# A change to a kernel

A Trainium2 kernel in raw Bass. Each change is traced through the code before it is run; then its result is given, and at the end why.

## The inputs

From the reference program:

~~~python
kernel_name = 'mk_prb_d1_jaxref_r2_a3d7d2'
~~~

The reference program's inputs, by name, type and shape:

~~~text
L0_attn_x: float32 [4, 2048, 512]
L0_attn_g: float32 [512]
L0_attn_Wqkv: float32 [512, 1536]
L0_attn_Wo: float32 [512, 512]
L0_ffn_wg: float32 [512, 128]
L0_ffn_we: float32 [128, 512, 512]
~~~

## The kernel

This version passes the check below. Parts that the changes do not touch are left out, as marked.

~~~python
from contextlib import ExitStack
import concourse.bass as bass
from concourse import mybir
F32 = mybir.dt.float32
F32R = mybir.dt.float32r
BF16 = mybir.dt.bfloat16
I32 = mybir.dt.int32
U32 = mybir.dt.uint32
I8 = mybir.dt.int8
ALU = mybir.AluOpType
ACT = mybir.ActivationFunctionType
AX = mybir.AxisListType
P = 128
NUM_HEADS = 16
LN_EPS = 1e-5
RMS_EPS = 1e-6
GATE_EPS = 1.1920929e-07
MASKED = -3.0e38
def wait(eng, sem, value):
    if isinstance(value, int) and value <= 0:
        return
    eng.wait_ge(sem, value)
class Chain:
    def __init__(self, eng, sem, base):
        self.eng, self.sem, self.base, self.n = eng, sem, base, 0
    def did(self, ins):
        ins.then_inc(self.sem, 1)
        self.n += 1
    def settle(self):
        self.eng.wait_ge(self.sem, self.base + self.n)
def repeated(eng, count, body):
    body(0)
    with eng.Fori(1, count - 1) as i:
        body(i)
    body(count - 1)
def is_last(i, count):
    return isinstance(i, int) and i == count - 1
def is_first(i):
    return isinstance(i, int) and i == 0
def telephone_moe(nc, x, g, wqkv, wo, wg, we, out):
    B, S, D = x.shape
    T = B * S
    E = wg.shape[1]
    CAP = P
    KT = D // P
    H, DH = NUM_HEADS, D // NUM_HEADS
    SCALE = float(DH) ** -0.5
    NT = T // P
    TB = 4
    NB = NT // TB
    EB = 4
    NE = E // EB
    NP = NT // 2
    GRP = H // 4
    PER_SEQ = S // P // TB
# ... lines 56 to 58 left out
    xa_rows = nc.dram_tensor("xa_rows", [T, D], F32, kind="Internal")
    xpx_rows = nc.dram_tensor("xpx_rows", [T, D], F32, kind="Internal")
    yb_rows = nc.dram_tensor("yb_rows", [E * CAP, D], F32, kind="Internal")
    ctx = ExitStack()
    early = ExitStack()
    with ctx:
        def sb(name, shape, dt=F32, where=ctx):
            return where.enter_context(nc.sbuf_tensor(name, shape, dt))
        def sem(name):
            return ctx.enter_context(nc.semaphore(name))
        def sems(name, n):
            return [sem(f"{name}{k}") for k in range(n)]
        wqkv_hi = sb("wqkv_hi", [P, KT, 3 * D], F32R)
        wqkv_lo = sb("wqkv_lo", [P, KT, 3 * D], F32R)
        wo_hi = sb("wo_hi", [P, KT, D], F32R)
        wo_lo = sb("wo_lo", [P, KT, D], F32R)
        ident = sb("ident", [P, P])
        above = sb("above", [P, 4, P], I8)
# ... lines 77 to 79 left out
        slot2 = sb("slot2", [P, NT], I32)
        w1 = sb("w1", [P, NT])
        w2 = sb("w2", [P, NT])
        def early_sb(name, shape, dt=F32):
            return sb(name, shape, dt, early)
        tri = early_sb("tri", [P, P], BF16)
        ones = early_sb("ones", [P, P], BF16)
        zeros = early_sb("zeros", [P, 2 * P], BF16)
        iota_row = early_sb("iota_row", [P, P])
        tile_no = early_sb("tile_no", [P, NT])
        lane = early_sb("lane", [P, 1])
        gvec = early_sb("gvec", [P, KT])
        wgate = early_sb("wgate", [P, KT, E])
        raw = early_sb("raw", [P, 2, KT * D])
        x1 = early_sb("x1", [P, TB, D])
        xa1 = early_sb("xa1", [P, TB, D])
        xp1 = early_sb("xp1", [P, TB, D])
        xT1 = early_sb("xT1", [P, 2, KT, P])
        bn6 = early_sb("bn6", [P, TB, 6])
        mv = early_sb("mv", [P, TB, 2])
        ve = early_sb("ve", [P, TB])
        root = early_sb("root", [P, TB])
        rstd = early_sb("rstd", [P, TB])
# ... lines 103 to 114 left out
        e2 = early_sb("e2", [P, NT])
        loc1 = early_sb("loc1", [P, NT])
        rank2 = early_sb("rank2", [P, NT])
        base2 = early_sb("base2", [P, NT])
        loc2 = early_sb("loc2", [P, NT])
        loc4 = early_sb("loc4", [P, 2, TB])
        logit_now = early_sb("logit_now", [P, TB, E])
        mask = early_sb("mask", [P, TB, 2 * E], BF16)
        before = early_sb("before", [P, TB, 2 * E], BF16)
        place = early_sb("place", [P, TB, 2 * CAP], BF16)
        junk = early_sb("junk", [P, 4, P])
        junk2 = early_sb("junk2", [P, 4, P])
        nbias = early_sb("nbias", [P, TB])
        rplus = early_sb("rplus", [P, TB])
        nbias_x = early_sb("nbias_x", [P, TB])
        junk_z = early_sb("junk_z", [P, 2, P])
        count1 = early_sb("count1", [P, E])
        ids_hi = early_sb("ids_hi", [P, CAP])
        ids = early_sb("ids", [P, CAP])
        idx_all = early_sb("idx_all", [P, E], I32)
        zsum = early_sb("zsum", [P, NT])
        nmax = early_sb("nmax", [P, NT])
        ga = early_sb("ga", [P, NT])
        gb = early_sb("gb", [P, NT])
        gc = early_sb("gc", [P, NT])
        wexp = early_sb("wexp", [P, EB, KT, D])
        idx_now = early_sb("idx_now", [P, EB], I32)
        rows = early_sb("rows", [P, EB, D])
        rowsT, ysb = xT1, x1
        early.close()
        q_stack = sb("q_stack", [P, 2, H, 2 * P], F32R)
        k_stack = sb("k_stack", [P, 2, H, 2 * P], F32R)
        kq_hi = sb("kq_hi", [P, 2, GRP, 2 * P], F32R)
        kq_lo = sb("kq_lo", [P, 2, GRP, 2 * P], F32R)
        xT_hi = sb("xT_hi", [P, KT, 2 * P], F32R)
        xT_lo = sb("xT_lo", [P, KT, 2 * P], F32R)
        v_sb = sb("v_sb", [P, 4, D])
        v_change = sb("v_change", [P, 2, D])
        xa3 = sb("xa3", [P, 2, 2, D])
# ... lines 154 to 166 left out
        banks = [ctx.enter_context(nc.psum_tensor(f"bank{k}", [P, 512], F32)) for k in range(8)]
        t_ps, logit_ps, pos_ps, table_ps, y_ps = banks[0:2], banks[2:4], banks[4:6], banks[6], banks[2:4]
        score_ps = [[banks[0], banks[1]], [banks[2], banks[3]]]
        pT_ps, o_ps, unit_ps = banks[4], banks[5], banks[6:8]
        const_made = sem("const_made")
        gvec_in, wgate_in, raw_in = sem("gvec_in"), sem("wgate_in"), sems("raw_in", 2)
        weights_split, raw_scaled, raw_rounded = sem("weights_split"), sem("raw_scaled"), sem("raw_rounded")
        x_in = sems("x_in", TB)
        stat_step, route_step, late_step = sem("stat_step"), sem("route_step"), sem("late_step")
        root_wanted, root_made = sem("root_wanted"), sem("root_made")
        factors_made, xa_made, xpx_made = sem("factors_made"), sem("xa_made"), sem("xpx_made")
        xa_out, xpx_out = sems("xa_out", TB), sems("xpx_out", TB)
        t_done, xT_made = sem("t_done"), sem("xT_made")
        logits_done, logits_kept, logits_ranked = sem("logits_done"), sem("logits_kept"), sem("logits_ranked")
        mask_made, pos_done, pos_read = sem("mask_made"), sem("pos_done"), sem("pos_read")
        place_made, table_done = sem("place_made"), sem("table_done")
        count_done, place2_made, table2_done = sem("count_done"), sem("place2_made"), sem("table2_done")
        ids_made, idsT_done, idx_made = sem("ids_made"), sem("idsT_done"), sem("idx_made")
        nmax_made, z_made, gate_exp = sem("nmax_made"), sem("z_made"), sem("gate_exp")
        wexp_in, rows_in, ysb_out = sems("wexp_in", EB), sems("rows_in", EB), sems("ysb_out", EB)
        idx_copied, rowsT_done, rowsT_made = sem("idx_copied"), sem("rowsT_done"), sem("rowsT_made")
        y_done, y_copied, routing_made = sem("y_done"), sem("y_copied"), sem("routing_made")
        xa3_in, acc_in, acc_out = sems("xa3_in", 2), sems("acc_in", 4), sems("acc_out", 4)
        y1_in, y2_in, slot_copied = sems("y1_in", 2), sems("y2_in", 2), sem("slot_copied")
        init3 = sem("init3")
        xT_tr, xT_hi_made, xT_split = sem("xT_tr"), sem("xT_hi_made"), sem("xT_split")
# ... lines 193 to 202 left out
        def strided(ap, k):
            return ap.rearrange("p (c k) -> p k c", k=KT)[:, k, :]
        CONSTS = 11
        STACKED, STACK_DMAS = 3, 12
        KP = STACKED * DH
        def apart(ins):
            return ins.wait_op(const_made, CONSTS, "sem-ge")
        def experts_done(eng):
            eng.wait_ge(routing_made, 1)
            for b in range(EB):
                eng.wait_ge(ysb_out[b], 16 * NE)
        @block.sync
        def _(sp):
            def load_x(n, j):
                sp.dma_start(x1[:, j, :], x_rows[bass.ds(n * P, P), :]).then_inc(x_in[j], 16)
            for j in range(TB):
                load_x(j, j)
            sp.dma_start(wgate[:, :, :], wg.rearrange("(p k) e -> p k e", k=KT)).then_inc(wgate_in, 16)
            sp.dma_start(gvec[:, :], g.rearrange("(p k) -> p k", k=KT)).then_inc(gvec_in, 16)
            def load_expert(e, b):
                sp.dma_start(wexp[:, b, :, :], we[bass.ds(e, 1), :, :].rearrange("e (p k) f -> p (e k) f", k=KT)).then_inc(wexp_in[b], 16)
            for b in range(EB):
                load_expert(b, b)
            def norm_body(i):
                for j in range(TB):
                    n = i * TB + j
                    wait(sp, xa_made, n + 1)
                    sp.dma_start(xa_rows[bass.ds(n * P, P), :], xa1[:, j, :]).then_inc(xa_out[j], 16)
                    wait(sp, xpx_made, n + 1)
                    sp.dma_start(xpx_rows[bass.ds(n * P, P), :], xp1[:, j, :]).then_inc(xpx_out[j], 16)
                    if not is_last(i, NB):
                        load_x(n + TB, j)
            repeated(sp, NB, norm_body)
            def expert_loads(i):
                for b in range(EB):
                    n = i * EB + b
                    wait(sp, y_done, n + 1)
                    load_expert(n + EB, b)
# ... lines 241 to 243 left out
            def load_xa3(pair, h):
                sp.dma_start(xa3[:, h, :, :], xa_rows[bass.ds(pair * 2 * P, 2 * P), :].rearrange("(a p) d -> p a d", p=P)).then_inc(xa3_in[h], 16)
            def load_acc(n, slot):
                sp.dma_start(acc[:, slot, :], xpx_rows[bass.ds(n * P, P), :]).then_inc(acc_in[slot], 16)
            def stack(dst, src, done, h):
                for r in range(STACKED):
                    for q in range(4):
                        sp.dma_start(dst[32 * r:32 * r + 32, h, 4 * q:4 * q + 4, :].bitcast(F32),
                                     src[r][32 * q:32 * q + 32, :, :].bitcast(F32)).then_inc(done, 16)
            K_PARTS = [kq_hi[:, 0], kq_lo[:, 0], kq_hi[:, 0]]
            Q_PARTS = [kq_hi[:, 1], kq_hi[:, 1], kq_lo[:, 1]]
            def stack_pair(pair, h):
                wait(sp, kq_split, pair * 8 + 4)
                wait(sp, score_done, (pair - 1) * 8 + 4)
                stack(k_stack, K_PARTS, k_stacked, h)
                wait(sp, kq_split, pair * 8 + 8)
                stack(q_stack, Q_PARTS, q_stacked, h)
            def store(n, slot):
                wait(sp, fin_done, n * 2 + 2)
                sp.dma_start(out_rows[bass.ds(n * P, P), :], acc[:, slot, :]).then_inc(acc_out[slot], 16)
            load_xa3(0, 0)
            load_xa3(1, 1)
# ... lines 266 to 268 left out
            def pair_body(i, h):
# ... lines 270 to 274 left out
                for n, slot in ((pair * 2 + 1, (2 * h + 1) % 4), (pair * 2 + 2, (2 * h + 2) % 4)):
# ... lines 276 to 279 left out
                    load_acc(n, slot)
                if not (last and h == 1):
                    stack_pair(pair + 1, 1 - h)
                if not (is_first(i) and h == 0):
                    store(pair * 2 - 1, (2 * h - 1) % 4)
                store(pair * 2, 2 * h)
            def body(i):
                for h in range(2):
                    pair_body(i, h)
            repeated(sp, NB, body)
            store(NT - 1, 3)
            for k in range(4):
                sp.wait_ge(acc_out[k], 16 * NB)
        @block.gpsimd
        def _(pool):
            gp = nc.gpsimd
            gp.memset(ident[:, :], 0.0).then_inc(const_made, 1)
            gp.memset(tri[:, :], 1.0).then_inc(const_made, 1)
            gp.memset(ones[:, :], 1.0).then_inc(const_made, 1)
            gp.memset(zeros[:, :], 0.0).then_inc(const_made, 1)
            gp.memset(keep_prev[:, :], 1.0).then_inc(const_made, 1)
            gp.iota(iota_row[:, :], [[1, P]], base=0, channel_multiplier=0, allow_small_or_imprecise_dtypes=True).then_inc(const_made, 1)
            gp.iota(tile_no[:, :], [[1, NT]], base=0, channel_multiplier=0, allow_small_or_imprecise_dtypes=True).then_inc(const_made, 1)
            gp.iota(lane[:, :], [[1, 1]], base=0, channel_multiplier=1, allow_small_or_imprecise_dtypes=True).then_inc(const_made, 1)
            gp.memset(prev_cap[:, :], -MASKED).then_inc(const_made, 1)
            gp.memset(above[:, :, :], 1).then_inc(const_made, 1)
            gp.memset(before[:, 0, :], 0.0).then_inc(const_made, 1)
            pool.wait_ge(const_made, CONSTS)
            gp.affine_select(out=ident[:, :], in_=ident[:, :], compare_op=ALU.not_equal, fill=1.0, base=0,
                             pattern=[[-1, P]], channel_multiplier=1).then_inc(const_made, 1)
            gp.affine_select(out=tri[:, :], in_=tri[:, :], compare_op=ALU.is_gt, fill=0.0, base=0,
                             pattern=[[1, P]], channel_multiplier=-1).then_inc(const_made, 1)
            gp.affine_select(out=keep_prev[:, :], in_=keep_prev[:, :], compare_op=ALU.is_gt, fill=0.0, base=0,
                             pattern=[[0, 4], [-1, P]], channel_multiplier=1).then_inc(const_made, 1)
            gp.affine_select(out=above[:, :, :], in_=above[:, :, :], compare_op=ALU.is_gt, fill=0.0, base=0,
                             pattern=[[0, 4], [1, P]], channel_multiplier=-1).then_inc(const_made, 1)
            for b in range(B):
                gp.memset(prev_cap[:, b * PER_SEQ:b * PER_SEQ + 1], MASKED).then_inc(const_made, 1)
            def load_raw(c):
                if c < KT:
                    pool.dma_start(raw[:, c % 2, 0:3 * D], wqkv.rearrange("(p k) n -> p k n", k=KT)[:, c, :]).then_inc(raw_in[c % 2], 16)
                else:
                    pool.dma_start(raw[:, c % 2, :].rearrange("p (k n) -> p k n", k=KT), wo.rearrange("(k p) n -> p k n", p=P)).then_inc(raw_in[c % 2], 16)
            def split_raw(c):
                pool.wait_ge(raw_in[c % 2], 16 * (c // 2 + 1))
                if c < KT:
                    part, hi, lo = raw[:, c % 2, 0:3 * D], wqkv_hi[:, c, :], wqkv_lo[:, c, :]
                    gp.tensor_scalar(part, part, gvec[:, c:c + 1], None, ALU.mult).then_inc(raw_scaled, 1)
                    pool.wait_ge(raw_scaled, c + 1)
                else:
                    part, hi, lo = raw[:, c % 2, :], wo_hi[:, :, :].rearrange("p k n -> p (k n)"), wo_lo[:, :, :].rearrange("p k n -> p (k n)")
                gp.tensor_copy(hi, part).then_inc(raw_rounded, 1)
                pool.wait_ge(raw_rounded, c + 1)
                gp.tensor_tensor(lo, part, hi.bitcast(F32), ALU.subtract).then_inc(weights_split, 1)
                pool.wait_ge(weights_split, c + 1)
            pool.wait_ge(gvec_in, 16)
            load_raw(0)
            load_raw(1)
            def norm_body(i):
                wait(pool, factors_made, i + 1)
                for j in range(TB):
                    wait(pool, xpx_out[j], i * 16)
                    apart(gp.tensor_scalar(xp1[:, j, :], x1[:, j, :], rplus[:, j:j + 1], nbias_x[:, j:j + 1],
                                           ALU.mult, ALU.add)).then_inc(xpx_made, 1)
            repeated(pool, NB, norm_body)
            for c in range(KT + 1):
                split_raw(c)
                if c + 2 <= KT:
                    load_raw(c + 2)
            for j in range(TB):
                pool.wait_ge(xa_out[j], 16 * NB)
            pool.wait_ge(idx_made, 1)
            def expert_body(i):
                for b in range(EB):
                    n = i * EB + b
                    wait(pool, rows_in[b], i * 16)
                    wait(pool, rowsT_done, n + 1 - EB)
                    gp.tensor_copy(idx_now[:, b:b + 1], idx_all[:, bass.ds(n, 1)]).then_inc(idx_copied, 1)
                    wait(pool, idx_copied, n + 1)
                    apart(gp.indirect_dma_start(rows[:, b, :], None, xa_rows[:, :],
                                          bass.IndirectOffsetOnAxis(ap=idx_now[:, b:b + 1], axis=0))).then_inc(rows_in[b], 16)
            repeated(pool, NE, expert_body)
            experts_done(pool)
            gp.memset(v_sb[:, 3, :], 0.0).then_inc(init3, 1)
            gp.memset(k_stack[:, 1, :, :].bitcast(F32), 0.0).then_inc(init3, 1)
            def scale_probs(step, s):
                wait(pool, rsum_made, step + 1)
                part = probs[:, s % 2, :].rearrange("p (h c) -> p h c", h=4)
                gp.tensor_tensor(part, part, rsum[:, s % 2, :].unsqueeze(2).to_broadcast([P, 4, P]), ALU.mult).then_inc(probs_scaled, 1)
            def mask_probs(step, s):
                wait(pool, pT_copied, step + 1)
                gp.tensor_tensor(pT_prev[:, s % 2, :], pT_all[:, s % 2, :], keep_prev[:, :], ALU.mult).then_inc(pT_made, 1)
            def change_values(n, j):
                wait(pool, v_made, n * 2 + 2)
                wait(pool, pv_done, n * 4 - 4)
                gp.tensor_tensor(v_change[:, j % 2, :], v_sb[:, (j - 1) % 4, :], v_sb[:, j, :], ALU.subtract).then_inc(v_changed, 1)
            scale_probs(0, 0)
            change_values(0, 0)
            def gather_body(i):
                for j in range(TB):
                    n, a = i * TB + j, j % 2
                    wait(pool, comb_step, (n - 1) * 2)
                    gp.tensor_copy(slot_now[:, a, 0:1], slot1[:, bass.ds(n, 1)]).then_inc(slot_copied, 1)
                    gp.tensor_copy(slot_now[:, a, 1:2], slot2[:, bass.ds(n, 1)]).then_inc(slot_copied, 1)
                    wait(pool, slot_copied, n * 2 + 2)
                    apart(gp.indirect_dma_start(y1[:, a, :], None, yb_rows[:, :],
                                          bass.IndirectOffsetOnAxis(ap=slot_now[:, a, 0:1], axis=0))).then_inc(y1_in[a], 16)
                    apart(gp.indirect_dma_start(y2[:, a, :], None, yb_rows[:, :],
                                          bass.IndirectOffsetOnAxis(ap=slot_now[:, a, 1:2], axis=0))).then_inc(y2_in[a], 16)
                    for grp in range(4):
                        if not (is_last(i, NB) and j == TB - 1 and grp == 3):
# ... lines 391 to 395 left out
        SCHEDULE = [
# ... lines 397 to 405 left out
        AHEAD = [0, 0, 0, 0, 2, 0, 0, 0]
        READ_EARLY = [1, 1, 1, 1, 0, 0, 0, 1]
        UNITS = [u for step in SCHEDULE for u in step]
        PROJECTION = ([(u, -2) for u in UNITS if u[0] == "xT"] + [(u, -1) for u in UNITS if u[0] in ("kq", "v")]
                      + [(u, -1) for u in UNITS if u[0] == "xT"])
        assert len(UNITS) == 18
        def unit_exists(unit, i, h):
            kind, a, _ = unit
            if kind == "xT":
                return not is_last(i, NB)
            if kind in ("kq", "v"):
                return not (is_last(i, NB) and h == 1)
            return not (a == 1 and is_first(i) and h == 0)
        def unit_index(unit, pair):
            kind, a, c = unit
            if kind == "xT":
                return pair * 2 + 4 + a
            if kind == "v":
                return pair * 4 + 4 + 2 * a + c
            if kind == "kq":
                return pair * 8 + 8 + 4 * a + c
            n = pair * 2 - 1 if a == 1 else pair * 2
            return n * 2 + c
        CONSUMED = {"xT": xT_split, "kq": kq_split, "v": v_made, "wo": fin_done}
        @block.tensor
        def _(pe):
            mm = nc.tensor.matmul
            pe.wait_ge(const_made, CONSTS + 4)
            pe.wait_ge(wgate_in, 16)
            mm(table_ps[:, 0:2 * CAP], zeros[:, 0:P], zeros[:, :], start=True, stop=True)
            def transposes(i, j):
                n = i * TB + j
                wait(pe, xa_made, n + 1)
                wait(pe, xT_made, n - 1)
                for k in range(KT):
                    ins = nc.tensor.transpose(t_ps[j % 2][:, k * P:(k + 1) * P], strided(xa1[:, j, :], k), ident[:, :])
                ins.then_inc(t_done, 1)
            def logits(i, j):
                n = i * TB + j
                wait(pe, xT_made, n + 1)
                wait(pe, logits_kept, n - 1)
                for k in range(KT):
                    ins = mm(logit_ps[j % 2][:, 0:E], xT1[:, j % 2, k, :], wgate[:, k, :], start=(k == 0), stop=(k == KT - 1))
                ins.then_inc(logits_done, 1)
            def positions(i, j):
                n = i * TB + j
                wait(pe, mask_made, n + 1)
                wait(pe, pos_read, n - 1)
                mm(pos_ps[j % 2][:, 0:2 * E], tri[:, :], mask[:, j, :], start=True, stop=False)
                mm(pos_ps[j % 2][:, 0:2 * E], ones[:, :], before[:, j, :], start=False, stop=True).then_inc(pos_done, 1)
            def table(sem_ready, sem_done, first_col, i, j):
                wait(pe, sem_ready, i * TB + j + 1)
                mm(table_ps[:, 0:2 * CAP], mask[:, j, first_col:first_col + E], place[:, j, :], start=False, stop=True,
                   skip_group_check=True).then_inc(sem_done, 1)
            def front(i, between):
                transposes(i, 0)
                transposes(i, 1)
                logits(i, 0)
                between(0)
                transposes(i, 2)
                between(1)
                logits(i, 1)
                between(2)
                transposes(i, 3)
                between(3)
                logits(i, 2)
                logits(i, 3)
            front(0, lambda j: None)
            def norm_body(i):
                if is_last(i, NB):
                    for j in range(TB):
                        positions(i, j)
                else:
                    front(i + 1, lambda j: positions(i, j))
                for j in range(TB):
                    table(place_made, table_done, 0, i, j)
            repeated(pe, NB, norm_body)
            mm(pos_ps[0][:, 0:2 * E], ones[:, :], before[:, 0, :], start=True, stop=True).then_inc(count_done, 1)
            def second_body(i):
                for j in range(TB):
                    table(place2_made, table2_done, E, i, j)
            repeated(pe, NB, second_body)
            pe.wait_ge(ids_made, 1)
            nc.tensor.transpose(pos_ps[1][:, 0:P], ids[:, :], ident[:, :]).then_inc(idsT_done, 1)
            def rows_transposed(n, b, i):
                wait(pe, rows_in[b], i * 16 + 16)
                wait(pe, rowsT_made, n - 1)
                for k in range(KT):
                    ins = nc.tensor.transpose(t_ps[b % 2][:, k * P:(k + 1) * P], strided(rows[:, b, :], k), ident[:, :])
                ins.then_inc(rowsT_done, 1)
            def expert_product(n, b, i):
                wait(pe, rowsT_made, n + 1)
                wait(pe, wexp_in[b], i * 16 + 16)
                wait(pe, y_copied, n - 1)
                for k in range(KT):
                    ins = mm(y_ps[b % 2][:, :], rowsT[:, b % 2, k, :], wexp[:, b, k, :], start=(k == 0), stop=(k == KT - 1))
                ins.then_inc(y_done, 1)
            rows_transposed(0, 0, 0)
            def expert_body(i):
                for b in range(EB):
                    n = i * EB + b
                    if not (is_last(i, NE) and b == EB - 1):
                        rows_transposed(n + 1, (b + 1) % EB, i + (b + 1) // EB)
                    expert_product(n, b, i)
# ... lines 510 to 512 left out
            def half(u):
                return unit_ps[u % 2][:, 0:256]
            def split_product(dst, left_hi, left_lo, right_hi, right_lo, done):
                for k in range(KT):
                    for p, (a, b) in enumerate(((left_hi, right_hi), (left_hi, right_lo), (left_lo, right_hi))):
                        ins = mm(dst, a(k), b(k), start=(k == 0 and p == 0), stop=(k == KT - 1 and p == 2))
                ins.then_inc(done, 1)
# ... lines 520 to 580 left out
            def probs_transposed(i, h, s):
                step = (i * 2 + h) * 8 + s
                wait(pe, probs_scaled, step + 1)
                wait(pe, pT_copied, step)
                for hh in range(4):
                    ins = nc.tensor.transpose(pT_ps[:, hh * P:(hh + 1) * P], probs[:, s % 2, hh * P:(hh + 1) * P], ident[:, :])
                ins.then_inc(pT_done, 1)
            held = [None, None]
            def run_units(units, pair, h, i):
                for u, unit in units:
                    if not unit_exists(unit, i, h):
                        continue
                    if held[u % 2] is not None:
                        wait(pe, *held[u % 2])
                    run_unit(unit, u, pair, h)
                    held[u % 2] = (CONSUMED[unit[0]], unit_index(unit, pair) + 1)
# ... lines 597 to 627 left out
        def _(act):
            sc = nc.scalar
            def roots(i):
                for r in range(2):
                    wait(act, root_wanted, i * 2 + r + 1)
                    sc.activation(root[:, :], ve[:, :], ACT.Sqrt).then_inc(root_made, 1)
            def norms(i, js):
                for j in js:
                    n = i * TB + j
                    wait(act, xa_out[j], i * 16)
                    wait(act, t_done, n + 1 - TB)
                    sc.activation(xa1[:, j, :], x1[:, j, :], ACT.Identity, bias=nbias[:, j:j + 1], scale=comb[:, j:j + 1]).then_inc(xa_made, 1)
            def front(i):
                for j in range(TB):
                    n = i * TB + j
                    wait(act, t_done, n + 1)
                    wait(act, logits_done, n - 1)
                    sc.activation(xT1[:, j % 2, :, :], t_ps[j % 2][:, :], ACT.Copy).then_inc(xT_made, 1)
                    if j + 2 < TB:
                        norms(i, range(j + 2, j + 3))
                    if j:
                        keep(i, j - 1)
                keep(i, TB - 1)
            def keep(i, j):
                n = i * TB + j
                wait(act, logits_done, n + 1)
                sc.activation(logit_all[:, bass.ds(n, 1), :], logit_ps[j % 2][:, 0:E], ACT.Copy)
                wait(act, logits_ranked, n + 1 - TB)
                sc.activation(logit_now[:, j, :], logit_ps[j % 2][:, 0:E], ACT.Copy).then_inc(logits_kept, 1)
            def tiles(i):
                roots(i)
                wait(act, factors_made, i + 1)
                norms(i, range(2))
                front(i)
            tiles(0)
            def norm_body(i):
                if not is_last(i, NB):
                    tiles(i + 1)
# ... lines 666 to 668 left out
            def sums(i):
                for j in range(TB):
                    n = i * TB + j
                    if j >= 2:
                        wait(act, z_made, n - 1)
                    elif not is_first(i):
                        wait(act, z_made, n - 1)
                    sc.activation(junk_z[:, j % 2, :], logit_all[:, bass.ds(n, 1), :], ACT.Exp, bias=nmax[:, bass.ds(n, 1)],
                                  scale=ir2[:, bass.ds(n, 1)], accum_out=zsum[:, bass.ds(n, 1)]).then_inc(z_made, 1)
            repeated(act, NB, sums)
            sc.activation(gb[:, :], ga[:, :], ACT.Exp).then_inc(gate_exp, 1)
            def expert_body(i):
                for b in range(EB):
                    n = i * EB + b
                    wait(act, y_done, n + 1)
                    wait(act, ysb_out[b], i * 16)
                    sc.activation(ysb[:, b, :], y_ps[b % 2][:, :], ACT.Copy).then_inc(y_copied, 1)
                    wait(act, y_copied, n + 1)
                    act.dma_start(yb_rows[bass.ds(n * P, P), :], ysb[:, b, :]).then_inc(ysb_out[b], 16)
            repeated(act, NE, expert_body)
            experts_done(act)
            def half(u):
                return unit_ps[u % 2][:, 0:256]
# ... lines 692 to 707 left out
            def copy_pT(i, h, s):
                step = (i * 2 + h) * 8 + s
                wait(act, pT_done, step + 1)
                wait(act, pv_done, step - 1)
                sc.activation(pT_all[:, s % 2, :], pT_ps[:, :], ACT.Copy).then_inc(pT_copied, 1)
            def read_o(n):
                wait(act, pv_done, n * 4 + 4)
                wait(act, h_done, n * 2)
                sc.activation(oT_hi[:, :, :], o_ps[:, :], ACT.Copy).then_inc(oT_hi_made, 1)
            h_now = [0]
            def v_slot(pair, a):
                return 2 * (1 - h_now[0]) + a
            def exps(i, h, s):
                if s >= 8:
                    i, h, s = (i, 1, s - 8) if h == 0 else (i + 1, 0, s - 8)
                step = (i * 2 + h) * 8 + s
                wait(act, nmx_made, step + 1)
                wait(act, pT_done, step - 1)
                for hh in range(4):
                    ins = sc.activation(probs[:, s % 2, hh * P:(hh + 1) * P], score_ps[s % 2][1][:, hh * P:(hh + 1) * P], ACT.Exp,
                                        bias=nmx[:, s % 2, hh:hh + 1], scale=SCALE,
                                        accum_out=psum_row[:, s % 2, hh:hh + 1])
                ins.then_inc(probs_made, 1)
# ... lines 731 to 763 left out
        def _(dve):
            ve_ = nc.vector
            STATS, ROUTE = 22, 24
            def newton(chain, y, v):
                chain.settle()
                chain.did(ve_.scalar_tensor_tensor(tmp4[:, :], y[:, :], -0.5, y[:, :], ALU.mult, ALU.mult))
                chain.settle()
                chain.did(ve_.tensor_tensor(tmp4[:, :], tmp4[:, :], v[:, :], ALU.mult))
                chain.settle()
                chain.did(ve_.scalar_tensor_tensor(y[:, :], tmp4[:, :], 1.5, y[:, :], ALU.add, ALU.mult))
            def stats(i):
# ... lines 775 to 781 left out
                chain.settle()
                ve_.tensor_scalar(ve[:, :], mv[:, :, 1], LN_EPS, None, ALU.add).then_inc(root_wanted, 1)
                wait(dve, root_made, i * 2 + 1)
                chain.did(ve_.reciprocal(rstd[:, :], root[:, :]))
# ... lines 786 to 790 left out
                chain.settle()
                ve_.tensor_scalar(ve[:, :], ms[:, :], RMS_EPS, None, ALU.add).then_inc(root_wanted, 1)
                wait(dve, root_made, i * 2 + 2)
                chain.did(ve_.reciprocal(r2[:, :], root[:, :]))
# ... lines 795 to 806 left out
            def onehots(chain, i, j, col, value, dst):
                return ve_.tensor_scalar(dst, iota_row[:, :], value, None, ALU.is_equal)
            def route(i):
                chain = Chain(dve, route_step, i * ROUTE)
                now = bass.ds(i * TB, TB)
                for j in range(TB):
                    wait(dve, logits_kept, i * TB + j + 1)
                    chain.did(apart(ve_.max(top8[:, j, :], logit_now[:, j, :])))
                chain.settle()
                for j in range(TB):
                    apart(ve_.max_index(idx8[:, j, :], top8[:, j, :], logit_now[:, j, :])).then_inc(logits_ranked, 1)
                wait(dve, logits_ranked, (i + 1) * TB)
                for c, (keep_e, keep_l) in enumerate(((e1, l1), (e2, l2))):
                    chain.did(ve_.tensor_copy(e12[:, c, :], idx8[:, :, c]))
                    chain.did(ve_.tensor_copy(keep_e[:, now], idx8[:, :, c]))
                    chain.did(ve_.tensor_copy(keep_l[:, now], top8[:, :, c]))
                chain.settle()
                for j in range(TB):
                    n = i * TB + j
                    wait(dve, table_done, n + 1 - TB)
                    for c in range(2):
                        chain.did(ve_.tensor_scalar(mask[:, j, c * E:(c + 1) * E], iota_row[:, :], e12[:, c, j:j + 1], None, ALU.is_equal))
                    if j == TB - 1:
                        wait(dve, mask_made, i * TB + j)
                        wait(dve, pos_done, i * TB + 1)
                    chain.settle()
                    if j:
                        wait(dve, mask_made, n)
                    elif not is_first(i):
                        wait(dve, mask_made, i * TB)
                    ve_.tensor_tensor(before[:, (j + 1) % TB, :], before[:, j, :], mask[:, j, :], ALU.add).then_inc(mask_made, 1)
                for j in range(TB):
                    n = i * TB + j
                    wait(dve, pos_done, n + 1)
                    chain.did(ve_.scalar_tensor_tensor(junk[:, j, :], pos_ps[j % 2][:, 0:E], 1.0, mask[:, j, 0:E], ALU.mult, ALU.mult,
                                                       accum_out=loc4[:, 0, j:j + 1]))
                    ve_.scalar_tensor_tensor(junk2[:, j, :], pos_ps[j % 2][:, E:2 * E], 1.0, mask[:, j, E:2 * E], ALU.mult, ALU.mult,
                                             accum_out=loc4[:, 1, j:j + 1]).then_inc(pos_read, 1)
                wait(dve, pos_read, (i + 1) * TB)
                chain.settle()
                for j in range(TB):
                    n = i * TB + j
                    ve_.tensor_scalar(place[:, j, 0:CAP], iota_row[:, :], loc4[:, 0, j:j + 1], lane[:, :], ALU.is_equal, ALU.mult)
                    ve_.tensor_scalar(place[:, j, CAP:2 * CAP], iota_row[:, :], loc4[:, 0, j:j + 1], tile_no[:, bass.ds(n, 1)],
                                      ALU.is_equal, ALU.mult).then_inc(place_made, 1)
                chain.did(ve_.tensor_copy(loc1[:, now], loc4[:, 0, :]))
                chain.did(ve_.tensor_copy(rank2[:, now], loc4[:, 1, :]))
                wait(dve, place_made, (i + 1) * TB)
                chain.settle()
                assert chain.n == ROUTE, chain.n
            dve.wait_ge(const_made, CONSTS + 4 + B)
            stats(0)
            def norm_body(i):
                if not is_last(i, NB):
                    stats(i + 1)
                route(i)
            repeated(dve, NB, norm_body)
            dve.wait_ge(count_done, 1)
            late = Chain(dve, late_step, 0)
            late.did(ve_.tensor_copy(count1[:, :], pos_ps[0][:, 0:E]))
            late.did(ve_.tensor_tensor(gc[:, :], l2[:, :], l1[:, :], ALU.subtract))
            ve_.scalar_tensor_tensor(nmax[:, :], l1[:, :], -1.0, ir2[:, :], ALU.mult, ALU.mult).then_inc(nmax_made, 1)
            late.settle()
            ve_.tensor_tensor(ga[:, :], gc[:, :], ir2[:, :], ALU.mult).then_inc(nmax_made, 1)
            BASE = late.n
            def second_places(i):
                chain = Chain(dve, late_step, i * 3 * TB + BASE)
                for j in range(TB):
                    n = i * TB + j
                    chain.did(ve_.scalar_tensor_tensor(junk[:, j, :], iota_row[:, :], e2[:, bass.ds(n, 1)], count1[:, :],
                                                       ALU.is_equal, ALU.mult, accum_out=base2[:, bass.ds(n, 1)]))
                chain.settle()
                for j in range(TB):
                    n = i * TB + j
                    chain.did(ve_.tensor_tensor(loc2[:, bass.ds(n, 1)], base2[:, bass.ds(n, 1)], rank2[:, bass.ds(n, 1)], ALU.add))
                chain.settle()
                for j in range(TB):
                    n = i * TB + j
                    if is_first(i):
                        wait(dve, table_done, NT)
                    wait(dve, table2_done, n + 1 - TB)
                    chain.did(ve_.tensor_scalar(mask[:, j, E:2 * E], iota_row[:, :], e2[:, bass.ds(n, 1)], None, ALU.is_equal))
                    ve_.tensor_scalar(place[:, j, 0:CAP], iota_row[:, :], loc2[:, bass.ds(n, 1)], lane[:, :], ALU.is_equal, ALU.mult)
                    ve_.tensor_scalar(place[:, j, CAP:2 * CAP], iota_row[:, :], loc2[:, bass.ds(n, 1)], tile_no[:, bass.ds(n, 1)],
                                      ALU.is_equal, ALU.mult).then_inc(place2_made, 1)
                chain.settle()
            repeated(dve, NB, second_places)
            dve.wait_ge(table2_done, NT)
            late = Chain(dve, late_step, BASE + 3 * TB * NB)
            late.did(ve_.tensor_scalar(ids_hi[:, :], table_ps[:, CAP:2 * CAP], float(P), None, ALU.mult))
            late.settle()
            ve_.tensor_tensor(ids[:, :], table_ps[:, 0:CAP], ids_hi[:, :], ALU.add).then_inc(ids_made, 1)
            dve.wait_ge(idsT_done, 1)
            ve_.tensor_copy(idx_all[:, :], pos_ps[1][:, 0:P]).then_inc(idx_made, 1)
            def expert_body(i):
                for b in range(EB):
                    n = i * EB + b
                    wait(dve, rowsT_done, n + 1)
                    wait(dve, y_done, n - 1)
                    ve_.tensor_copy(rowsT[:, b % 2, :, :], t_ps[b % 2][:, :].rearrange("p (k c) -> p k c", k=KT)).then_inc(rowsT_made, 1)
            repeated(dve, NE, expert_body)
            dve.wait_ge(z_made, NT)
            dve.wait_ge(gate_exp, 1)
            def step(ins):
                late.did(ins)
                late.settle()
            step(ve_.reciprocal(ga[:, :], zsum[:, :]))
            step(ve_.tensor_tensor(gb[:, :], gb[:, :], ga[:, :], ALU.mult))
            step(ve_.tensor_tensor(gc[:, :], ga[:, :], gb[:, :], ALU.add))
            step(ve_.tensor_scalar(gc[:, :], gc[:, :], GATE_EPS, None, ALU.max))
            step(ve_.reciprocal(zsum[:, :], gc[:, :]))
# ... lines 918 to 927 left out
            def half(u):
                return unit_ps[u % 2][:, 0:256]
            def read_unit(unit, u, pair):
# ... lines 931 to 940 left out
                elif kind == "wo":
                    wait(dve, h_done, idx + 1)
                    slot = (2 * h_now[0] + (0 if a == 0 else -1)) % 4
                    cols = slice(c * 256, (c + 1) * 256)
                    ve_.tensor_tensor(acc[:, slot, cols], half(u), acc[:, slot, cols], ALU.add).then_inc(fin_done, 1)
            h_now = [0]
            MERGE = 2 * 16 + 4
            def merge(i, h, s, chain):
# ... lines 949 to 960 left out
                chain.settle()
                ve_.tensor_scalar(nmx[:, s % 2, :], mx[:, s % 2, :], -SCALE, None, ALU.mult).then_inc(nmx_made, 1)
            def invert_sums(i, h, s):
                if s == 8:
                    i, h, s = (i, 1, 0) if h == 0 else (i + 1, 0, 0)
                step = (i * 2 + h) * 8 + s
                wait(dve, probs_made, step + 1)
                wait(dve, probs_scaled, step - 1)
                ve_.reciprocal(rsum[:, s % 2, :], psum_row[:, s % 2, :]).then_inc(rsum_made, 1)
            def split_o(n):
                wait(dve, oT_hi_made, n + 1)
                ve_.tensor_tensor(oT_lo[:, :, :], o_ps[:, :].rearrange("p (k c) -> p k c", k=KT), oT_hi[:, :, :].bitcast(F32),
                                  ALU.subtract).then_inc(oT_split, 1)
            def combine(n, a, slot, i):
                k = i
                wait(dve, acc_in[slot], k * 16 + 16)
                rounds = k * 2 + (slot // 2) + 1
                wait(dve, y1_in[a], rounds * 16)
                wait(dve, y2_in[a], rounds * 16)
                ve_.scalar_tensor_tensor(acc[:, slot, :], y1[:, a, :], w1[:, bass.ds(n, 1)], acc[:, slot, :], ALU.mult, ALU.add).then_inc(comb_step, 1)
                wait(dve, comb_step, n * 2 + 1)
                ve_.scalar_tensor_tensor(acc[:, slot, :], y2[:, a, :], w2[:, bass.ds(n, 1)], acc[:, slot, :], ALU.mult, ALU.add).then_inc(comb_step, 1)
            for u, (unit, pair) in enumerate(PROJECTION):
                read_unit(unit, u, pair)
# ... lines 985 to 988 left out
            FIRST = chain.n
# ... lines 990 to 1028 left out
_INS = ["L0_attn_x", "L0_attn_g", "L0_attn_Wqkv", "L0_attn_Wo", "L0_ffn_wg", "L0_ffn_we"]
def kernel(**inputs):
# ... lines 1031 to 1035 left out
    for name in _INS:
        a = np.ascontiguousarray(inputs[name])
        arrays[f"in_{name}"] = a
        args.append(nc.dram_tensor(f"in_{name}", a.shape, mybir.dt.from_np(a.dtype), kind="ExternalInput").ap())
    out = nc.dram_tensor("out", arrays["in_L0_attn_x"].shape, F32, kind="ExternalOutput").ap()
# ... lines 1041 to 1044 left out
~~~

## The check

Each version is built for the chip and then run in the instruction-level simulator with its race detector on. The run must end, and the outputs must be finite and agree with the reference within bounds. A version can fail by a data race, a semaphore race, a deadlock, NaN or inf, wrong values, a read of memory that it has not written, or a refusal by the build. The simulator fills memory that was never written with NaN and refuses most reads of bytes that still belong to an earlier tile. The race detector takes semaphore waits and drains, with what follows from them, as order. Queue order serves between TensorE's matmuls and transposes, except in the row-tile case below; on another engine it does not order a compute instruction's write after an earlier compute instruction's read, whatever the distance. It also counts as data races, when nothing orders them, two engines on one PSUM bank and 32-partition quadrant, reads included; two matmuls from different row tiles of one tiling mode into one bank and quadrant; and two Pool instructions in which different Q7 cores both read or both write the same 16 partitions, the cores being counted from each operand's start partition. A wait on an engine's compute instruction covers its earlier compute instructions. Most reads of SBUF or PSUM bytes last written under another tensor's name are refused, padding included.

## Change 1, to the kernel above

~~~diff
--- before.py
+++ after.py
@@ -86,11 +86,10 @@
         ones = early_sb("ones", [P, P], BF16)
         zeros = early_sb("zeros", [P, 2 * P], BF16)
         iota_row = early_sb("iota_row", [P, P])
-        tile_no = early_sb("tile_no", [P, NT])
-        lane = early_sb("lane", [P, 1])
+        lane_tile = early_sb("lane_tile", [P, NT, 2])
+        mask2_all = early_sb("mask2_all", [P, NT, E], BF16)
         gvec = early_sb("gvec", [P, KT])
         wgate = early_sb("wgate", [P, KT, E])
-        raw = early_sb("raw", [P, 2, KT * D])
         x1 = early_sb("x1", [P, TB, D])
         xa1 = early_sb("xa1", [P, TB, D])
         xp1 = early_sb("xp1", [P, TB, D])
@@ -141,6 +140,7 @@
         idx_now = early_sb("idx_now", [P, EB], I32)
         rows = early_sb("rows", [P, EB, D])
         rowsT, ysb = xT1, x1
+        raw = [rows[:, :, :].rearrange("p b d -> p (b d)"), xp1[:, :, :].rearrange("p b d -> p (b d)")]
         early.close()
         q_stack = sb("q_stack", [P, 2, H, 2 * P], F32R)
         k_stack = sb("k_stack", [P, 2, H, 2 * P], F32R)
@@ -180,6 +180,7 @@
         logits_done, logits_kept, logits_ranked = sem("logits_done"), sem("logits_kept"), sem("logits_ranked")
         mask_made, pos_done, pos_read = sem("mask_made"), sem("pos_done"), sem("pos_read")
         place_made, table_done = sem("place_made"), sem("table_done")
+        mask2_kept, base_step = sem("mask2_kept"), sem("base_step")
         count_done, place2_made, table2_done = sem("count_done"), sem("place2_made"), sem("table2_done")
         ids_made, idsT_done, idx_made = sem("ids_made"), sem("idsT_done"), sem("idx_made")
         nmax_made, z_made, gate_exp = sem("nmax_made"), sem("z_made"), sem("gate_exp")
@@ -299,8 +300,8 @@
             gp.memset(zeros[:, :], 0.0).then_inc(const_made, 1)
             gp.memset(keep_prev[:, :], 1.0).then_inc(const_made, 1)
             gp.iota(iota_row[:, :], [[1, P]], base=0, channel_multiplier=0, allow_small_or_imprecise_dtypes=True).then_inc(const_made, 1)
-            gp.iota(tile_no[:, :], [[1, NT]], base=0, channel_multiplier=0, allow_small_or_imprecise_dtypes=True).then_inc(const_made, 1)
-            gp.iota(lane[:, :], [[1, 1]], base=0, channel_multiplier=1, allow_small_or_imprecise_dtypes=True).then_inc(const_made, 1)
+            gp.iota(lane_tile[:, :, 1], [[1, NT]], base=0, channel_multiplier=0, allow_small_or_imprecise_dtypes=True).then_inc(const_made, 1)
+            gp.iota(lane_tile[:, :, 0], [[0, NT]], base=0, channel_multiplier=1, allow_small_or_imprecise_dtypes=True).then_inc(const_made, 1)
             gp.memset(prev_cap[:, :], -MASKED).then_inc(const_made, 1)
             gp.memset(above[:, :, :], 1).then_inc(const_made, 1)
             gp.memset(before[:, 0, :], 0.0).then_inc(const_made, 1)
@@ -317,31 +318,43 @@
                 gp.memset(prev_cap[:, b * PER_SEQ:b * PER_SEQ + 1], MASKED).then_inc(const_made, 1)
             def load_raw(c):
                 if c < KT:
-                    pool.dma_start(raw[:, c % 2, 0:3 * D], wqkv.rearrange("(p k) n -> p k n", k=KT)[:, c, :]).then_inc(raw_in[c % 2], 16)
+                    pool.dma_start(raw[c % 2][:, 0:3 * D], wqkv.rearrange("(p k) n -> p k n", k=KT)[:, c, :]).then_inc(raw_in[c % 2], 16)
                 else:
-                    pool.dma_start(raw[:, c % 2, :].rearrange("p (k n) -> p k n", k=KT), wo.rearrange("(k p) n -> p k n", p=P)).then_inc(raw_in[c % 2], 16)
+                    pool.dma_start(raw[c % 2].rearrange("p (k n) -> p k n", k=KT), wo.rearrange("(k p) n -> p k n", p=P)).then_inc(raw_in[c % 2], 16)
             def split_raw(c):
                 pool.wait_ge(raw_in[c % 2], 16 * (c // 2 + 1))
                 if c < KT:
-                    part, hi, lo = raw[:, c % 2, 0:3 * D], wqkv_hi[:, c, :], wqkv_lo[:, c, :]
+                    part, hi, lo = raw[c % 2][:, 0:3 * D], wqkv_hi[:, c, :], wqkv_lo[:, c, :]
                     gp.tensor_scalar(part, part, gvec[:, c:c + 1], None, ALU.mult).then_inc(raw_scaled, 1)
                     pool.wait_ge(raw_scaled, c + 1)
                 else:
-                    part, hi, lo = raw[:, c % 2, :], wo_hi[:, :, :].rearrange("p k n -> p (k n)"), wo_lo[:, :, :].rearrange("p k n -> p (k n)")
+                    part, hi, lo = raw[c % 2], wo_hi[:, :, :].rearrange("p k n -> p (k n)"), wo_lo[:, :, :].rearrange("p k n -> p (k n)")
                 gp.tensor_copy(hi, part).then_inc(raw_rounded, 1)
                 pool.wait_ge(raw_rounded, c + 1)
                 gp.tensor_tensor(lo, part, hi.bitcast(F32), ALU.subtract).then_inc(weights_split, 1)
                 pool.wait_ge(weights_split, c + 1)
             pool.wait_ge(gvec_in, 16)
             load_raw(0)
-            load_raw(1)
             def norm_body(i):
                 wait(pool, factors_made, i + 1)
                 for j in range(TB):
                     wait(pool, xpx_out[j], i * 16)
                     apart(gp.tensor_scalar(xp1[:, j, :], x1[:, j, :], rplus[:, j:j + 1], nbias_x[:, j:j + 1],
                                            ALU.mult, ALU.add)).then_inc(xpx_made, 1)
-            repeated(pool, NB, norm_body)
+            def keep_masks(i):
+                for j in range(TB):
+                    n = i * TB + j
+                    wait(pool, mask_made, n + 1)
+                    gp.tensor_copy(mask2_all[:, bass.ds(n, 1), :], mask[:, j, E:2 * E]).then_inc(mask2_kept, 1)
+            norm_body(0)
+            def keep_body(i):
+                if not is_last(i, NB):
+                    norm_body(i + 1)
+                keep_masks(i)
+            repeated(pool, NB, keep_body)
+            for j in range(TB):
+                pool.wait_ge(xpx_out[j], 16 * NB)
+            load_raw(1)
             for c in range(KT + 1):
                 split_raw(c)
                 if c + 2 <= KT:
@@ -453,10 +466,9 @@
                 wait(pe, pos_read, n - 1)
                 mm(pos_ps[j % 2][:, 0:2 * E], tri[:, :], mask[:, j, :], start=True, stop=False)
                 mm(pos_ps[j % 2][:, 0:2 * E], ones[:, :], before[:, j, :], start=False, stop=True).then_inc(pos_done, 1)
-            def table(sem_ready, sem_done, first_col, i, j):
+            def table(sem_ready, sem_done, experts, i, j):
                 wait(pe, sem_ready, i * TB + j + 1)
-                mm(table_ps[:, 0:2 * CAP], mask[:, j, first_col:first_col + E], place[:, j, :], start=False, stop=True,
-                   skip_group_check=True).then_inc(sem_done, 1)
+                mm(table_ps[:, 0:2 * CAP], experts, place[:, j, :], start=False, stop=True, skip_group_check=True).then_inc(sem_done, 1)
             def front(i, between):
                 transposes(i, 0)
                 transposes(i, 1)
@@ -478,12 +490,13 @@
                 else:
                     front(i + 1, lambda j: positions(i, j))
                 for j in range(TB):
-                    table(place_made, table_done, 0, i, j)
+                    table(place_made, table_done, mask[:, j, 0:E], i, j)
             repeated(pe, NB, norm_body)
             mm(pos_ps[0][:, 0:2 * E], ones[:, :], before[:, 0, :], start=True, stop=True).then_inc(count_done, 1)
             def second_body(i):
                 for j in range(TB):
-                    table(place2_made, table2_done, E, i, j)
+                    table(place2_made, table2_done, mask2_all[:, bass.ds(i * TB + j, 1), :].rearrange("p a e -> p (a e)"), i, j)
+            pe.wait_ge(mask2_kept, NT)
             repeated(pe, NB, second_body)
             pe.wait_ge(ids_made, 1)
             nc.tensor.transpose(pos_ps[1][:, 0:P], ids[:, :], ident[:, :]).then_inc(idsT_done, 1)
@@ -824,6 +837,7 @@
                 for j in range(TB):
                     n = i * TB + j
                     wait(dve, table_done, n + 1 - TB)
+                    wait(dve, mask2_kept, n + 1 - TB)
                     for c in range(2):
                         chain.did(ve_.tensor_scalar(mask[:, j, c * E:(c + 1) * E], iota_row[:, :], e12[:, c, j:j + 1], None, ALU.is_equal))
                     if j == TB - 1:
@@ -846,9 +860,9 @@
                 chain.settle()
                 for j in range(TB):
                     n = i * TB + j
-                    ve_.tensor_scalar(place[:, j, 0:CAP], iota_row[:, :], loc4[:, 0, j:j + 1], lane[:, :], ALU.is_equal, ALU.mult)
-                    ve_.tensor_scalar(place[:, j, CAP:2 * CAP], iota_row[:, :], loc4[:, 0, j:j + 1], tile_no[:, bass.ds(n, 1)],
-                                      ALU.is_equal, ALU.mult).then_inc(place_made, 1)
+                    ve_.scalar_tensor_tensor(place[:, j, :].rearrange("p (a c) -> p a c", a=2), iota_row[:, :].unsqueeze(1).to_broadcast([P, 2, CAP]),
+                                             loc4[:, 0, j:j + 1], lane_tile[:, bass.ds(n, 1), :].rearrange("p a b -> p (a b)").unsqueeze(2).to_broadcast([P, 2, CAP]),
+                                             ALU.is_equal, ALU.mult).then_inc(place_made, 1)
                 chain.did(ve_.tensor_copy(loc1[:, now], loc4[:, 0, :]))
                 chain.did(ve_.tensor_copy(rank2[:, now], loc4[:, 1, :]))
                 wait(dve, place_made, (i + 1) * TB)
@@ -868,31 +882,26 @@
             ve_.scalar_tensor_tensor(nmax[:, :], l1[:, :], -1.0, ir2[:, :], ALU.mult, ALU.mult).then_inc(nmax_made, 1)
             late.settle()
             ve_.tensor_tensor(ga[:, :], gc[:, :], ir2[:, :], ALU.mult).then_inc(nmax_made, 1)
-            BASE = late.n
+            def second_bases(i):
+                for j in range(TB):
+                    n = i * TB + j
+                    wait(dve, base_step, n + 1 - TB)
+                    ve_.scalar_tensor_tensor(junk[:, j, :], iota_row[:, :], e2[:, bass.ds(n, 1)], count1[:, :],
+                                             ALU.is_equal, ALU.mult, accum_out=base2[:, bass.ds(n, 1)]).then_inc(base_step, 1)
+            repeated(dve, NB, second_bases)
+            dve.wait_ge(base_step, NT)
+            late.did(ve_.tensor_tensor(loc2[:, :], base2[:, :], rank2[:, :], ALU.add))
+            late.settle()
+            dve.wait_ge(table_done, NT)
             def second_places(i):
-                chain = Chain(dve, late_step, i * 3 * TB + BASE)
                 for j in range(TB):
                     n = i * TB + j
-                    chain.did(ve_.scalar_tensor_tensor(junk[:, j, :], iota_row[:, :], e2[:, bass.ds(n, 1)], count1[:, :],
-                                                       ALU.is_equal, ALU.mult, accum_out=base2[:, bass.ds(n, 1)]))
-                chain.settle()
-                for j in range(TB):
-                    n = i * TB + j
-                    chain.did(ve_.tensor_tensor(loc2[:, bass.ds(n, 1)], base2[:, bass.ds(n, 1)], rank2[:, bass.ds(n, 1)], ALU.add))
-                chain.settle()
-                for j in range(TB):
-                    n = i * TB + j
-                    if is_first(i):
-                        wait(dve, table_done, NT)
                     wait(dve, table2_done, n + 1 - TB)
-                    chain.did(ve_.tensor_scalar(mask[:, j, E:2 * E], iota_row[:, :], e2[:, bass.ds(n, 1)], None, ALU.is_equal))
-                    ve_.tensor_scalar(place[:, j, 0:CAP], iota_row[:, :], loc2[:, bass.ds(n, 1)], lane[:, :], ALU.is_equal, ALU.mult)
-                    ve_.tensor_scalar(place[:, j, CAP:2 * CAP], iota_row[:, :], loc2[:, bass.ds(n, 1)], tile_no[:, bass.ds(n, 1)],
-                                      ALU.is_equal, ALU.mult).then_inc(place2_made, 1)
-                chain.settle()
+                    ve_.scalar_tensor_tensor(place[:, j, :].rearrange("p (a c) -> p a c", a=2), iota_row[:, :].unsqueeze(1).to_broadcast([P, 2, CAP]),
+                                             loc2[:, bass.ds(n, 1)], lane_tile[:, bass.ds(n, 1), :].rearrange("p a b -> p (a b)").unsqueeze(2).to_broadcast([P, 2, CAP]),
+                                             ALU.is_equal, ALU.mult).then_inc(place2_made, 1)
             repeated(dve, NB, second_places)
             dve.wait_ge(table2_done, NT)
-            late = Chain(dve, late_step, BASE + 3 * TB * NB)
             late.did(ve_.tensor_scalar(ids_hi[:, :], table_ps[:, CAP:2 * CAP], float(P), None, ALU.mult))
             late.settle()
             ve_.tensor_tensor(ids[:, :], table_ps[:, 0:CAP], ids_hi[:, :], ALU.add).then_inc(ids_made, 1)
~~~

### Trace

1. The diff, hunk by hunk.
- Early buffers: `tile_no`, `lane` and `raw` go; `lane_tile` [P, NT, 2] F32 and `mask2_all` [P, NT, E] BF16 come.
- `raw` becomes a list of flat views: `rows` for even c, `xp1` for odd c.
- New semaphores `mask2_kept` and `base_step`.
- Two iotas write the interleaved columns of `lane_tile`.
- `load_raw`/`split_raw` use the views; `load_raw(1)` moves after the norm loop; Pool gains `keep_masks`.
- PE `table` takes its stationary operand as an argument; the second pass reads `mask2_all` after `mask2_kept` >= NT.
- DVE `route` waits `mask2_kept`; the two `place` writes merge into one `scalar_tensor_tensor`.
- Second places: bases in their own loop on `base_step`, one whole `loc2` add, no mask rebuild, and a single `late` chain.

2. Shapes. The transposes fill `t_ps` with KT*P columns and `xT1` is copied from the whole 512-column bank, so KT=4 and D=512. `rows` is EB*D = 2048 elements, `xp1` is TB*D = 2048, and the old `raw` half was KT*D = 2048. The Wo load needs 2048 and the Wqkv loads need 1536. The views hold them.

3. Does `raw[0]` meet other users of `rows`? c runs 0..4, and c = 0, 2, 4 use `rows`. `load_raw(0)` is the first access. `load_raw(2)` follows `split_raw(0)`, which ends in `pool.wait_ge(weights_split, c + 1)`, so reads and in-place writes are finished. The expert gathers into `rows` are issued by Pool after `split_raw(4)`'s same wait with value 5. The `raw_in[0]` waits are 16, 32, 48, one load in flight at a time. PE reads `rows` only after `rows_in`. That closes.

4. Does `raw[1]` meet users of `xp1`? The readers printed are the stores `sp.dma_start(xpx_rows[...], xp1[:, j, :])`, counted on `xpx_out[j]`. Each j gets NB stores, and `pool.wait_ge(xpx_out[j], 16 * NB)` for all four j precedes `load_raw(1)`. Every store follows `xpx_made`, so Pool's own writes are covered as well. `raw_in[1]` waits are 16 and 32; `load_raw(3)` follows `split_raw(1)`. Ordered by that wait loop.

5. Trip counts of the Pool loop. `norm_body(0)`, then `keep_body(0)` runs norm 1 and keep 0, a middle trip i runs norm i+1 and keep i, and `keep_body(NB-1)` runs only keep NB-1. Norms are 0..NB-1 once each, keeps likewise; `mask2_kept` ends at NT. PE's wait for NT can be met.

6. Can the new waits form a cycle? DVE order is stats(0), stats(1), route(0), stats(2), route(1), ... Pool order is norm 0, norm 1, keep 0, norm 2, keep 1, ...
- route(i) waits `mask2_kept` up to group i-1, so it needs keep(i-1), which needs norm(i) issued and `mask_made` of route(i-1).
- norm(i) waits `factors_made` i+1, from stats(i), which DVE runs before route(i-1). It also waits `xpx_out` of group i-1, whose stores need `xa_made` of group i-1 on ACT.
- ACT's tiles(i-1) need `logits_ranked` of route(i-2) and PE's front(i-1), which includes positions(i-2). All are at or before route(i-2).
- stats(i+1) may need x loads issued behind `xpx_made` of group i, which is norm(i), behind keep(i-2), behind route(i-2), earlier than stats(i+1) on DVE.

The last j of a group needs a further look. route(i) at j=3 waits `pos_done` i*TB+1, so positions(i,0) inside front(i+1), after transposes(i+1, 0..1). These need `xa_made` of group i+1, hence `xa_out[0..1]` of group i, hence Sync past `xpx_made` for tile (i,0), hence norm(i). norm(i) stands behind keep(i-2) only. keep(i) follows norm(i+1), which no route(i) mask needs. Every dependence goes to an earlier round, so no cycle.

7. Who protects `mask` while Pool copies it? Pool waits `mask_made` n+1, an increment on the `before` add, which follows `chain.settle()` after the mask writes. So the copied half is complete. DVE rewrites slot j in the next group after `mask2_kept` n+1-TB: for n=4 the value is 1, the copy of tile 0. First group: values -3..0 are skipped because they are ints. For the last trip, n=NT-1 waits NT-4. PE's use of the same slot is covered by the kept `table_done` wait. The write is closed by two waits.

8. `mask2_all` on the PE. All NT rows are written under that name before `pe.wait_ge(mask2_kept, NT)`. The operand is [128, E] BF16 with `place` BF16 as moving [128, 256]; partitions come from dim 0. The flattened `(a e)` with a=1 is contiguous. A register offset on a stationary operand is new among the printed PE lines; the Trainium skill does not say it is illegal, and nothing printed rules it out. It stays a small residual risk. The contents equal the old rebuild: `iota_row == e2`, since `e12` and `e2` are copied from the same `idx8` column.

9. The merged `place`. Viewed "(a c)", a=0 gets `lane_tile[..., 0]` (partition number) and a=1 gets `lane_tile[..., 1]` (tile number). `scalar_tensor_tensor` gives (iota == loc) * that, identical to the two old instructions. Both tensors start at partition 0, so the different-quadrant hang of two SBUF inputs does not arise. Patterns are [P, 2, 128] each, with zero steps for reads only. `in0` and `in1` are F32, written by the iotas whose increments DVE awaits with `CONSTS + 4 + B`. The iota count is still 11. Does `place_made` still count one per tile? Yes, one increment per j.

10. Overwriting `place`. In route the `table_done` wait per j precedes the writes. In the second pass `dve.wait_ge(table_done, NT)` comes first, then `table2_done` n+1-TB per slot. PE's `table` reads only after `place2_made` n+1. Ordered on both sides.

11. Second bases. `count1` is written with a `late` increment, and `late.settle()` at 2 comes before the loop. `e2` and `rank2` were settled at the end of route. `junk[:, j]` is reused after `base_step` n+1-TB: n=4 needs 1, the write of n=0; n=NT-1 needs NT-4. The accumulators of `base2` are all complete at `base_step` NT, before the `loc2` add.

12. The `late` chain. Base 0: `count1` 1, `gc` 2, `loc2` 3, `ids_hi` 4; each settle waits that same count, and the later `step` calls go on at 5. The removed chain took its 3*TB*NB increments and its settles together, so no wait asks for a number never reached. A use of `late_step` in the lines after `step` is left out.

13. Removed waits. Each old settle between base, sum and place is replaced by `base_step` NT and the settle at 3. The mask write that once followed the `table_done` wait in the second pass is gone.

14. Space and reuse. `raw` gave back 16384 bytes per partition; `mask2_all` takes 256 bytes per tile and `lane_tile` 8. For NT=64 the change is near zero. The growth is small for such sizes. The region is reused after `early.close()`; the new accesses precede `table2_done` or the expert phase, and `experts_done` guards the later writers. Two extra semaphores stay modest.

15. Weighing. No race, cycle or wrong value came out of the steps. The riskiest new access is the load of Wqkv parts into `xp1`, closed by `pool.wait_ge(xpx_out[j], 16 * NB)`; next is the reuse of `mask`, closed by `wait(dve, mask2_kept, n + 1 - TB)`. The forecast is that this version passes, with the register-offset stationary operand and left-out lines as the remaining doubt.

Verdict before the run: it passes the check (chance of passing: 80 in 100).

### Result

The version passed the check.

## Why change 1 passed

A near version failed with a data race:

~~~text
RaceCondition: Single-core race (core 0)
READ(mask2_all) without proper synchronization with prior op WRITE(mask2_all) which is Pool instruction #150, but this READ is only synchronized with Pool instructions through #149.
Prior Instruction I-707 :  PL TensorCopy wait:S[mask_made]>=61 out=[dt.bfloat16@mask2_all_set+7680:[[8192, 128], [1, 128]]] in=[dt.bfloat16@mask_set+128:[[1024, 128], [1, 128]]]  update:S[mask2_kept]++1
[cut]
~~~

From that version to this one:

~~~diff
--- before.py
+++ after.py
@@ -497,4 +497,5 @@
                 for j in range(TB):
                     table(place2_made, table2_done, mask2_all[:, bass.ds(i * TB + j, 1), :].rearrange("p a e -> p (a e)"), i, j)
+            pe.wait_ge(mask2_kept, NT)
             repeated(pe, NB, second_body)
             pe.wait_ge(ids_made, 1)
~~~

Copies of the second mask now feed the PE's second pass, so PE must know that Pool wrote every row of `mask2_all`. The indirect order runs through DVE: `wait(dve, mask2_kept, n + 1 - TB)` before each mask rewrite, then `place_made` to PE. The message fixes the sizes: a row of 8192 with tiles of 128 gives NT = 64. The last such wait, at n = 63, asks for 60, which covers copies 0 to 59 only.

The near version differs by one missing line, `pe.wait_ge(mask2_kept, NT)`. Its message names the write at offset 7680, tile 60 (7680/128), with `mask_made` >= 61: Pool instruction #150, while the read is ordered only through #149, likely the copy of tile 59. The reader, whose id is not printed, is likely the second-pass `table` matmul. No later `route` waits for tiles 60 to 63, so only the printed wait on PE covers them; `mask2_kept` ends at 64, so it is met.

The rule, from the stated check, is that semaphore waits and drains, with what follows from them, must order a write before a read by another engine; here that is a semaphore wait on PE. The skill says the same of engines: they run in parallel and synchronize only through semaphores. The passing run settles nothing about the chip.

The trace in hindsight. Step 8 decided it: it places all NT copies before `pe.wait_ge(mask2_kept, NT)`, the line whose absence gives the race. It did not work out that the DVE waits of step 7 stop at 60 and leave tiles 60 to 63 open. Step 15 ranked the `xp1` load as riskiest and did not mention this wait.

Step 9 is false in "The iota count is still 11": there are three iotas; 11 is the count of first `const_made` increments, eight of them memsets.

The build and simulator accept the register-offset stationary operand, which ends the doubt of steps 8 and 15 there. Step 12 left later uses of `late_step` to unprinted lines, and step 14 guessed NT = 64, which the near version's message bears out.

To carry over. When a buffer filled by one engine is handed to another and the only order is a reuse wait that trails by TB tiles, check the last TB writes: they need an order of their own, such as a wait on the final count.
